# Bilinear field-pair interaction: per-pair weight matmul times the second field

A Trainium2 kernel in raw Bass, and a series of changes to it. Each change is traced through the code, then its result is given.

The kernel walks 32 batch tiles of 128 rows; each tile runs 30 units of field pairs over 31744 output columns, and the first and last tiles are peeled from a two-tile loop. ACT rounds `x` and `w` to float32r high parts, Pool and the Vector engine subtract to get the low parts, and the Tensor engine transposes field groups and multiplies twice, with high and low swapped, so that all four partial products accumulate in PSUM. The Vector engine multiplies each PSUM unit by the second field from `x_rows` into one of five `stage` slots, and SP stores it. In the first tile, `w` arrives in 31 chunks through five `w_raw` slots and stays in SBUF for all later tiles. Counting semaphores order the engines, chiefly these: `w_high_ready` and `w_low_ready` for chunks, `x_high_ready` and `x_low_ready` for splits, `group_turned` and `group_ready` for transposes, `unit_multiplied`, `unit_done` and `stored` for units.

## The reference

~~~python
import numpy as np
import jax
import jax.numpy as jnp
def _softmax(x, axis=-1):
    return jax.nn.softmax(x, axis=axis)
def _gelu(x):
    return jax.nn.gelu(x, approximate=True)
def _silu(x):
    return jax.nn.silu(x)
def _sigmoid(x):
    return jax.nn.sigmoid(x)
def _layernorm(x, axis=-1, eps=1e-5):
    m = jnp.mean(x, axis=axis, keepdims=True)
    v = jnp.var(x, axis=axis, keepdims=True)
    return (x - m) / jnp.sqrt(v + eps)
def _scatter_add(tgt, idx, src, axis=0):
    return tgt.at[idx].add(src)
def _segment_sum(src, seg, n):
    return jax.ops.segment_sum(src, seg, n)
kernel_name = 'mk_rec_standalone_d1_rec_724ae1'
def setup_inputs(seed: int = 0):
    np.random.seed(seed)
    _w = jnp.asarray
    def _rec_inputs():
        import jax
        import jax.numpy as jnp
        _rk = jax.random.key(seed)
        r_feature_emb = 7.22013e-05 + 1.00017 * jax.random.normal(jax.random.fold_in(_rk, 1), (4096, 32, 64), jnp.float32)
        return r_feature_emb
    r_feature_emb = _rec_inputs()
    def _L0_rec_setup():
        import jax, jax.numpy as jnp
        import numpy as np
        from itertools import combinations
        NUM_FIELDS = 32
        EMBED = 64
        PAIRS = np.array(list(combinations(range(NUM_FIELDS), 2)), dtype=np.int32)
        key = jax.random.key(seed)
        k1, k2 = jax.random.split(key)
        feature_emb = jax.random.normal(k1, (4096, NUM_FIELDS, EMBED), dtype=jnp.float32)
        W = jax.random.normal(k2, (PAIRS.shape[0], EMBED, EMBED), dtype=jnp.float32) * (1.0 / np.sqrt(EMBED))
        return {'feature_emb': feature_emb, 'W': W}
    _L0_rec_all = _L0_rec_setup()
    _L0_rec_in = {k: v for k, v in _L0_rec_all.items() if k in ('W', )}
    del _L0_rec_all
    return {
        "r_feature_emb": r_feature_emb,
        "L0_rec_W": _L0_rec_in["W"],
    }
def reference(r_feature_emb, L0_rec_W):
    import jax
    import jax.numpy as jnp
    def _L0_rec_ref(feature_emb, W):
        import jax, jax.numpy as jnp
        import numpy as np
        from itertools import combinations
        NUM_FIELDS = 32
        EMBED = 64
        PAIRS = np.array(list(combinations(range(NUM_FIELDS), 2)), dtype=np.int32)
        idx_i = jnp.asarray(PAIRS[:, 0])
        idx_j = jnp.asarray(PAIRS[:, 1])
        v_i = feature_emb[:, idx_i, :]
        v_j = feature_emb[:, idx_j, :]
        proj = jnp.einsum('bpe,pfe->bpf', v_i, W)
        return proj * v_j
    y = _L0_rec_ref(r_feature_emb, L0_rec_W)
    return y
_drawn_inputs = setup_inputs
def setup_inputs(seed=0):
    import zlib
    import numpy as np
    out = dict(_drawn_inputs(seed))
    spreads = {}
    factors = {}
    for name, (base, spread) in spreads.items():
        noise = np.random.default_rng([zlib.crc32(name.encode()), seed]).standard_normal(out[name].shape)
        drawn = base * np.exp(spread * noise) if base else spread * noise
        out[name] = jnp.asarray(drawn.astype(out[name].dtype))
    for name, factor in factors.items():
        out[name] = (out[name] * factor).astype(out[name].dtype)
    return out
~~~

## The kernel

This version passes the check below.

~~~python
from contextlib import ExitStack
import concourse.bass as bass
from concourse import mybir
F32 = mybir.dt.float32
F32R = mybir.dt.float32r
MULT = mybir.AluOpType.mult
SUBTRACT = mybir.AluOpType.subtract
NOT_EQUAL = mybir.AluOpType.not_equal
COPY = mybir.ActivationFunctionType.Copy
P = 128
BATCH, FIELDS, EMBED = 4096, 32, 64
TILES = BATCH // P
PAIRS = FIELDS * (FIELDS - 1) // 2
COLS = PAIRS * EMBED
BANK = 512
HALF = 512
CHUNK = 2 * HALF
CHUNKS = COLS // CHUNK
UNIT_PAIRS = 24
UNIT_COLS = UNIT_PAIRS * EMBED
PSUM_SLOTS = 2
STAGES = 5
RAW_SLOTS = 5
GROUPS = FIELDS // 2
TURN_SLOTS = 2
XT_SLOTS = 4
AHEAD_GROUP = 1
AHEAD_W = 2
CHUNKS_AT_ONCE = 2
SPLIT_LOWER_AT = 20
SPLIT_UPPER_AT = 1
def first_pair(i):
    return i * (FIELDS - 1) - i * (i - 1) // 2
def plan():
    units = []
    for i in range(FIELDS - 1):
        pairs = FIELDS - 1 - i
        if pairs > UNIT_PAIRS:
            first = (pairs + 1) // 2
            units += [[(i, i + 1, first)], [(i, i + 1 + first, pairs - first)]]
        elif sum(p[2] for p in units[-1]) + pairs <= UNIT_PAIRS and pairs < UNIT_PAIRS // 2 + 1:
            units[-1].append((i, i + 1, pairs))
        else:
            units.append([(i, i + 1, pairs)])
    start = [first_pair(u[0][0]) + u[0][1] - u[0][0] - 1 for u in units] + [PAIRS]
    return [(u, s * EMBED, (e - s) * EMBED) for u, s, e in zip(units, start, start[1:])]
UNITS = plan()
N = len(UNITS)
assert N % PSUM_SLOTS == 0 and N % STAGES == 0 and GROUPS % XT_SLOTS == 0
ROUNDS = N // STAGES
FIRST_UNIT_OF_GROUP = [min(u for u in range(N) for p in UNITS[u][0] if p[0] // 2 == g)
                       for g in range(GROUPS)]
LAST_UNIT_OF_GROUP = [max(u for u in range(N) for p in UNITS[u][0] if p[0] // 2 == g)
                      for g in range(GROUPS)]
FIRST_UNIT_OF_CHUNK = [max(u for u in range(N) if UNITS[u][1] <= k * CHUNK) for k in range(CHUNKS)]
LAST_CHUNK_OF_UNIT = [(UNITS[u][1] + UNITS[u][2] - 1) // CHUNK for u in range(N)]
def groups_asked_at(u):
    ahead, v = divmod(u + AHEAD_GROUP, N)
    return [(ahead, g) for g in range(GROUPS) if FIRST_UNIT_OF_GROUP[g] == v]
assert SPLIT_LOWER_AT >= FIRST_UNIT_OF_GROUP[GROUPS // 2 - 1] - AHEAD_GROUP
def groups_asked_before():
    return [g for g in range(GROUPS) if FIRST_UNIT_OF_GROUP[g] < AHEAD_GROUP]
def chunks_asked_at(u):
    return [k for k in range(CHUNKS_AT_ONCE, CHUNKS) if max(FIRST_UNIT_OF_CHUNK[k] - AHEAD_W, 0) == u]
def group_fields(g):
    return [i for i in (2 * g, 2 * g + 1) if i < FIELDS - 1]
def matmul_pieces(unit, start):
    pieces, col = [], 0
    for i, _, pairs in unit:
        end, stretches = col + pairs * EMBED, []
        while col < end:
            n = min(end, (col // BANK + 1) * BANK) - col
            stretches.append((col, start + col, n))
            col += n
        pieces.append((i, stretches))
    return pieces
def build(nc, x, wt, out):
    with ExitStack() as ctx:
        def sbuf(name, shape, dtype=F32):
            return ctx.enter_context(nc.sbuf_tensor(name, shape, dtype))
        def psum(name, cols):
            return ctx.enter_context(nc.psum_tensor(name, [P, cols], F32))
        def sem(name):
            return ctx.enter_context(nc.semaphore(name))
        w = sbuf("w", [P, COLS], F32R)
        w_raw = sbuf("w_raw", [P, RAW_SLOTS, HALF])
        x_rows = sbuf("x_rows", [P, 2, FIELDS * EMBED])
        x_parts = sbuf("x_parts", [P, FIELDS, 2, EMBED], F32R)
        x_turned = sbuf("x_turned", [P, XT_SLOTS, 2, 2, P], F32R)
        stage = sbuf("stage", [P, STAGES, UNIT_COLS])
        identity = sbuf("identity", [P, P])
        products = [psum(f"products{s}", UNIT_COLS) for s in range(PSUM_SLOTS)]
        turned = [psum(f"turned{s}", BANK)[:, 0:2 * P].rearrange("p (i b) -> p i b", i=2)
                  for s in range(TURN_SLOTS)]
        x_group0_landed = sem("x_group0_landed")
        x_landed = [sem(f"x_landed{s}") for s in range(2)]
        w_landed = [sem(f"w_landed{s}") for s in range(RAW_SLOTS)]
        identity_zeroed = sem("identity_zeroed")
        identity_ready = sem("identity_ready")
        w_high_ready = sem("w_high_ready")
        w_low_ready = sem("w_low_ready")
        x_high_ready = sem("x_high_ready")
        x_low_ready = sem("x_low_ready")
        group_turned = sem("group_turned")
        group_ready = sem("group_ready")
        unit_multiplied = sem("unit_multiplied")
        unit_done = sem("unit_done")
        stored = [sem(f"stored{s}") for s in range(STAGES)]
        block = ctx.enter_context(nc.Block())
        def over_tiles(engine, step):
            step(0, 0, True, False)
            with engine.Fori(0, (TILES - 2) // 2) as n:
                step(2 * n + 1, 1, False, False)
                step(2 * n + 2, 0, False, False)
            step(TILES - 1, 1, False, True)
        def x_landings(t, buffer):
            return (t - buffer) * 8 + 16
        def splits(t, half):
            return 2 * t + half + 2
        def fields_of(half):
            return half * FIELDS // 2, (half + 1) * FIELDS // 2
        @block.sync
        def _(sp):
            def load_x(t, buffer):
                sp.dma_start(x_rows[:, buffer, :], x[bass.ds(t * P, P), :]).then_inc(x_landed[buffer], 16)
            def load_w(k):
                if k >= RAW_SLOTS:
                    sp.wait_ge(w_low_ready, k - RAW_SLOTS + 1)
                sp.dma_start(w_raw[:, k % RAW_SLOTS, :], wt[:, k * HALF:(k + 1) * HALF]) \
                    .then_inc(w_landed[k % RAW_SLOTS], 16)
            def tile(t, buffer, first, last):
                for u, (_, start, cols) in enumerate(UNITS):
                    if first:
                        for k in chunks_loaded_at(u):
                            load_w(k)
                    sp.wait_ge(unit_done, t * N + u + 1)
                    sp.dma_start(out[bass.ds(t * P, P), start:start + cols], stage[:, u % STAGES, 0:cols]) \
                        .then_inc(stored[u % STAGES], 16)
                    if u == 0 and not last:
                        load_x(t + 1, 1 - buffer)
            def chunks_loaded_at(u):
                ks = chunks_asked_at(u)
                return [k + RAW_SLOTS for k in (ks if u else [*range(CHUNKS_AT_ONCE), *ks])
                        if k + RAW_SLOTS < CHUNKS]
            sp.dma_start(x_rows[:, 0, 0:2 * EMBED], x[0:P, 0:2 * EMBED]).then_inc(x_group0_landed, 16)
            load_w(0)
            sp.dma_start(x_rows[:, 0, 2 * EMBED:], x[0:P, 2 * EMBED:]).then_inc(x_landed[0], 16)
            for k in range(1, RAW_SLOTS):
                load_w(k)
            over_tiles(sp, tile)
            for s in range(STAGES):
                sp.wait_ge(stored[s], 16 * ROUNDS * TILES)
        @block.gpsimd
        def _(pool):
            nc.gpsimd.memset(identity[:, :], 0.0).then_inc(identity_zeroed, 1)
            pool.wait_ge(identity_zeroed, 1)
            nc.gpsimd.affine_select(out=identity[:, :], in_=identity[:, :], compare_op=NOT_EQUAL, fill=1.0,
                                    base=0, pattern=[[-1, P]], channel_multiplier=1).then_inc(identity_ready, 1)
            def split_low(buffer, a, b, highs):
                pool.wait_ge(x_high_ready, highs)
                nc.gpsimd.tensor_tensor(
                    x_parts[:, a:b, 1, :].bitcast(F32),
                    x_rows[:, buffer, a * EMBED:b * EMBED].rearrange("p (i e) -> p i e", e=EMBED),
                    x_parts[:, a:b, 0, :].bitcast(F32), SUBTRACT).then_inc(x_low_ready, 1)
            def tile(t, buffer, first, last):
                split_low(buffer, *fields_of(1), splits(t, 1))
                if not last:
                    split_low(1 - buffer, *fields_of(0), splits(t + 1, 0))
            split_low(0, 0, 2, 1)
            split_low(0, 2, FIELDS // 2, splits(0, 0))
            over_tiles(pool, tile)
        @block.scalar
        def _(act):
            def split_high(buffer, a, b):
                nc.scalar.activation(
                    x_parts[:, a:b, 0, :],
                    x_rows[:, buffer, a * EMBED:b * EMBED].rearrange("p (i e) -> p i e", e=EMBED),
                    COPY).then_inc(x_high_ready, 1)
            def split_high_half(t, buffer, half, first):
                act.wait_ge(x_landed[buffer], x_landings(t, buffer))
                if not first:
                    act.wait_ge(group_turned, (t - 1) * GROUPS + (half + 1) * GROUPS // 2)
                split_high(buffer, *fields_of(half))
            def evacuate(t, g, first):
                act.wait_ge(group_turned, t * GROUPS + g + 1)
                if not first:
                    behind, before = divmod(g - XT_SLOTS, GROUPS)
                    act.wait_ge(unit_multiplied, (t + behind) * N + LAST_UNIT_OF_GROUP[before] + 1)
                n = len(group_fields(g))
                high, low = slice(0, EMBED), slice(EMBED, P)
                for rows, swapped, source in ((slice(0, P), 0, slice(0, P)), (high, 1, low), (low, 1, high)):
                    nc.scalar.activation(x_turned[rows, g % XT_SLOTS, swapped, 0:n, :],
                                         turned[g % TURN_SLOTS][source, 0:n, :], COPY) \
                        .then_inc(group_ready, 1)
            def round_w(k):
                act.wait_ge(w_landed[k % RAW_SLOTS], 16 * (k // RAW_SLOTS + 1))
                for half in range(2):
                    rows = slice(half * EMBED, (half + 1) * EMBED)
                    c = k * CHUNK + half * HALF
                    nc.scalar.activation(w[rows, c:c + HALF], w_raw[rows, k % RAW_SLOTS, :], COPY) \
                        .then_inc(w_high_ready, 1)
            def tile(t, buffer, first, last):
                for u in range(N):
                    for ahead, g in groups_asked_at(u):
                        if not (last and ahead):
                            evacuate(t + ahead, g, first and not ahead and g < XT_SLOTS)
                    if first:
                        for k in chunks_asked_at(u):
                            round_w(k)
                    if u == SPLIT_UPPER_AT:
                        split_high_half(t, buffer, 1, first)
                    if u == SPLIT_LOWER_AT and not last:
                        split_high_half(t + 1, 1 - buffer, 0, False)
            act.wait_ge(x_group0_landed, 16)
            split_high(0, 0, 2)
            round_w(0)
            for g in groups_asked_before():
                evacuate(0, g, True)
            act.wait_ge(x_landed[0], x_landings(0, 0))
            split_high(0, 2, FIELDS // 2)
            for k in range(1, CHUNKS_AT_ONCE):
                round_w(k)
            over_tiles(act, tile)
        @block.tensor
        def _(pe):
            def transpose(t, g, first):
                if first and g == 0:
                    pe.wait_ge(x_low_ready, 1)
                elif g in (0, GROUPS // 2) or first and g == 1:
                    pe.wait_ge(x_low_ready, splits(t, g // (GROUPS // 2)))
                if not first or g >= TURN_SLOTS:
                    pe.wait_ge(group_ready, 3 * (t * GROUPS + g - TURN_SLOTS + 1))
                for n, i in enumerate(group_fields(g)):
                    parts = x_parts[:, i, :, :].bitcast(F32).rearrange("p s e -> p (s e)")
                    last = nc.tensor.transpose(turned[g % TURN_SLOTS][:, n, :], parts, identity[:, :])
                last.then_inc(group_turned, 1)
            def multiply(t, u, first):
                unit, start, _ = UNITS[u]
                for g in range(GROUPS):
                    if FIRST_UNIT_OF_GROUP[g] == u:
                        pe.wait_ge(group_ready, 3 * (t * GROUPS + g + 1))
                if first:
                    pe.wait_ge(w_low_ready, LAST_CHUNK_OF_UNIT[u] + 1)
                if not first or u >= PSUM_SLOTS:
                    pe.wait_ge(unit_done, t * N + u - PSUM_SLOTS + 1)
                slot = products[u % PSUM_SLOTS]
                for i, stretches in matmul_pieces(unit, start):
                    for swapped in range(2):
                        weights = x_turned[:, i // 2 % XT_SLOTS, swapped, i % 2, :]
                        for c, wc, n in stretches:
                            last = nc.tensor.matmul(slot[:, c:c + n], weights, w[:, wc:wc + n],
                                                    start=(swapped == 0), stop=(swapped == 1))
                last.then_inc(unit_multiplied, 1)
            def tile(t, buffer, first, last):
                for u in range(N):
                    for ahead, g in groups_asked_at(u):
                        if not (last and ahead):
                            transpose(t + ahead, g, first and not ahead)
                    multiply(t, u, first)
            pe.wait_ge(identity_ready, 1)
            for g in groups_asked_before():
                transpose(0, g, True)
            over_tiles(pe, tile)
        @block.vector
        def _(dve):
            def split_w_low(k):
                for half in range(2):
                    rows = slice(half * EMBED, (half + 1) * EMBED)
                    across = slice((1 - half) * EMBED, (2 - half) * EMBED)
                    c = k * CHUNK + half * HALF
                    dve.wait_ge(w_high_ready, 2 * k + half + 1)
                    last = nc.vector.tensor_tensor(w[across, c:c + HALF], w_raw[rows, k % RAW_SLOTS, :],
                                                   w[rows, c:c + HALF].bitcast(F32), SUBTRACT)
                last.then_inc(w_low_ready, 1)
            def tile(t, buffer, first, last):
                if first:
                    for k in range(CHUNKS_AT_ONCE):
                        split_w_low(k)
                    dve.wait_ge(x_group0_landed, 16)
                dve.wait_ge(x_landed[buffer], x_landings(t, buffer))
                for u, (unit, _, _) in enumerate(UNITS):
                    if first:
                        for k in chunks_asked_at(u):
                            split_w_low(k)
                    dve.wait_ge(unit_multiplied, t * N + u + 1)
                    if not first or u >= STAGES:
                        dve.wait_ge(stored[u % STAGES], (t * ROUNDS + u // STAGES) * 16)
                    col = 0
                    for _, j, pairs in unit:
                        n = pairs * EMBED
                        done = nc.vector.tensor_tensor(stage[:, u % STAGES, col:col + n],
                                                       products[u % PSUM_SLOTS][:, col:col + n],
                                                       x_rows[:, buffer, j * EMBED:j * EMBED + n], MULT)
                        col += n
                    done.then_inc(unit_done, 1)
            over_tiles(dve, tile)
def kernel(r_feature_emb, L0_rec_W):
    import numpy as np
    import concourse.bacc as bacc
    from concourse.bass_utils import run_bass_kernel_spmd
    x = np.ascontiguousarray(r_feature_emb).reshape(BATCH, FIELDS * EMBED)
    w = np.asarray(L0_rec_W).reshape(CHUNKS, 2, HALF, EMBED)
    wt = np.ascontiguousarray(w.transpose(1, 3, 0, 2)).reshape(P, COLS // 2)
    nc = bacc.Bacc("TRN2", target_bir_lowering=False, num_devices=1)
    x_dram = nc.dram_tensor("x", x.shape, F32, kind="ExternalInput").ap()
    wt_dram = nc.dram_tensor("wt", wt.shape, F32, kind="ExternalInput").ap()
    out_dram = nc.dram_tensor("out", (BATCH, COLS), F32, kind="ExternalOutput").ap()
    build(nc, x_dram, wt_dram, out_dram)
    result = run_bass_kernel_spmd(nc, [{"x": x, "wt": wt}], core_ids=[0])
    return result.results[0]["out"].reshape(BATCH, PAIRS, EMBED)
~~~

## The check

Each version is built for the chip and then run in the instruction-level simulator with its race detector on. The run must end, and the outputs must be finite and agree with the reference within bounds. A version can fail by a data race (a PSUM bank conflict among them), a semaphore race, a deadlock, NaN or inf, wrong values, a read of memory that it has not written, or a refusal by the build. The simulator fills memory that was never written with NaN and refuses most reads of bytes that still belong to an earlier tile.

## Change 1, to the kernel above

~~~diff
--- before.py
+++ after.py
@@ -24,8 +24,8 @@
 GROUPS = FIELDS // 2
 TURN_SLOTS = 2
 XT_SLOTS = 4
-AHEAD_GROUP = 1
-AHEAD_W = 2
+AHEAD_GROUP = 2
+AHEAD_W = 3
 CHUNKS_AT_ONCE = 2
 SPLIT_LOWER_AT = 20
 SPLIT_UPPER_AT = 1
@@ -97,8 +97,10 @@
         w_landed = [sem(f"w_landed{s}") for s in range(RAW_SLOTS)]
         identity_zeroed = sem("identity_zeroed")
         identity_ready = sem("identity_ready")
-        w_high_ready = sem("w_high_ready")
-        w_low_ready = sem("w_low_ready")
+        w_high0_ready = sem("w_high0_ready")
+        w_high1_ready = sem("w_high1_ready")
+        w_low0_ready = sem("w_low0_ready")
+        w_low1_ready = sem("w_low1_ready")
         x_high_ready = sem("x_high_ready")
         x_low_ready = sem("x_low_ready")
         group_turned = sem("group_turned")
@@ -115,6 +117,13 @@
             step(TILES - 1, 1, False, True)
         def x_landings(t, buffer):
             return (t - buffer) * 8 + 16
+        lower, upper = slice(0, EMBED), slice(EMBED, P)
+        def w_cols(k, half):
+            return slice(k * CHUNK + half * HALF, k * CHUNK + (half + 1) * HALF)
+        def wait_for_w(engine, k):
+            engine.wait_ge(w_low0_ready, k + 1)
+            engine.wait_ge(w_low1_ready, k + 1)
+            engine.wait_ge(w_high1_ready, 2 * (k + 1))
         def splits(t, half):
             return 2 * t + half + 2
         def fields_of(half):
@@ -125,7 +134,7 @@
                 sp.dma_start(x_rows[:, buffer, :], x[bass.ds(t * P, P), :]).then_inc(x_landed[buffer], 16)
             def load_w(k):
                 if k >= RAW_SLOTS:
-                    sp.wait_ge(w_low_ready, k - RAW_SLOTS + 1)
+                    wait_for_w(sp, k - RAW_SLOTS)
                 sp.dma_start(w_raw[:, k % RAW_SLOTS, :], wt[:, k * HALF:(k + 1) * HALF]) \
                     .then_inc(w_landed[k % RAW_SLOTS], 16)
             def tile(t, buffer, first, last):
@@ -162,13 +171,28 @@
                     x_parts[:, a:b, 1, :].bitcast(F32),
                     x_rows[:, buffer, a * EMBED:b * EMBED].rearrange("p (i e) -> p i e", e=EMBED),
                     x_parts[:, a:b, 0, :].bitcast(F32), SUBTRACT).then_inc(x_low_ready, 1)
-            def tile(t, buffer, first, last):
-                split_low(buffer, *fields_of(1), splits(t, 1))
-                if not last:
-                    split_low(1 - buffer, *fields_of(0), splits(t + 1, 0))
+            def split_w_low(k):
+                pool.wait_ge(w_high1_ready, 2 * k + 1)
+                nc.gpsimd.tensor_tensor(w[upper, w_cols(k, 1)], w_raw[upper, k % RAW_SLOTS, :],
+                                        w[upper, w_cols(k, 1)].bitcast(F32), SUBTRACT).then_inc(w_low1_ready, 1)
+            def split_w_lows(chunks, splits_before):
+                if chunks:
+                    pool.wait_ge(x_low_ready, splits_before)
+                    for k in chunks:
+                        split_w_low(k)
+                    pool.wait_ge(w_low1_ready, chunks[-1] + 1)
+            def tile(t, buffer, first, last):
+                for u in range(N):
+                    if first:
+                        split_w_lows(chunks_asked_at(u), splits(0, u > SPLIT_UPPER_AT) + (u > SPLIT_LOWER_AT))
+                    if u == SPLIT_UPPER_AT:
+                        split_low(buffer, *fields_of(1), splits(t, 1))
+                    if u == SPLIT_LOWER_AT and not last:
+                        split_low(1 - buffer, *fields_of(0), splits(t + 1, 0))
             split_low(0, 0, 2, 1)
+            split_w_lows([0], 1)
             split_low(0, 2, FIELDS // 2, splits(0, 0))
-            over_tiles(pool, tile)
+            split_w_lows([*range(1, CHUNKS_AT_ONCE)], splits(0, 0))
         @block.scalar
         def _(act):
             def split_high(buffer, a, b):
@@ -187,18 +211,16 @@
                     behind, before = divmod(g - XT_SLOTS, GROUPS)
                     act.wait_ge(unit_multiplied, (t + behind) * N + LAST_UNIT_OF_GROUP[before] + 1)
                 n = len(group_fields(g))
-                high, low = slice(0, EMBED), slice(EMBED, P)
-                for rows, swapped, source in ((slice(0, P), 0, slice(0, P)), (high, 1, low), (low, 1, high)):
+                for rows, swapped, source in ((slice(0, P), 0, slice(0, P)), (lower, 1, upper), (upper, 1, lower)):
                     nc.scalar.activation(x_turned[rows, g % XT_SLOTS, swapped, 0:n, :],
                                          turned[g % TURN_SLOTS][source, 0:n, :], COPY) \
                         .then_inc(group_ready, 1)
             def round_w(k):
                 act.wait_ge(w_landed[k % RAW_SLOTS], 16 * (k // RAW_SLOTS + 1))
-                for half in range(2):
-                    rows = slice(half * EMBED, (half + 1) * EMBED)
-                    c = k * CHUNK + half * HALF
-                    nc.scalar.activation(w[rows, c:c + HALF], w_raw[rows, k % RAW_SLOTS, :], COPY) \
-                        .then_inc(w_high_ready, 1)
+                raw = w_raw[:, k % RAW_SLOTS, :]
+                nc.scalar.activation(w[lower, w_cols(k, 0)], raw[lower, :], COPY).then_inc(w_high0_ready, 1)
+                nc.scalar.activation(w[upper, w_cols(k, 1)], raw[upper, :], COPY).then_inc(w_high1_ready, 1)
+                nc.scalar.activation(w[lower, w_cols(k, 1)], raw[upper, :], COPY).then_inc(w_high1_ready, 1)
             def tile(t, buffer, first, last):
                 for u in range(N):
                     for ahead, g in groups_asked_at(u):
@@ -240,7 +262,7 @@
                     if FIRST_UNIT_OF_GROUP[g] == u:
                         pe.wait_ge(group_ready, 3 * (t * GROUPS + g + 1))
                 if first:
-                    pe.wait_ge(w_low_ready, LAST_CHUNK_OF_UNIT[u] + 1)
+                    wait_for_w(pe, LAST_CHUNK_OF_UNIT[u])
                 if not first or u >= PSUM_SLOTS:
                     pe.wait_ge(unit_done, t * N + u - PSUM_SLOTS + 1)
                 slot = products[u % PSUM_SLOTS]
@@ -264,14 +286,9 @@
         @block.vector
         def _(dve):
             def split_w_low(k):
-                for half in range(2):
-                    rows = slice(half * EMBED, (half + 1) * EMBED)
-                    across = slice((1 - half) * EMBED, (2 - half) * EMBED)
-                    c = k * CHUNK + half * HALF
-                    dve.wait_ge(w_high_ready, 2 * k + half + 1)
-                    last = nc.vector.tensor_tensor(w[across, c:c + HALF], w_raw[rows, k % RAW_SLOTS, :],
-                                                   w[rows, c:c + HALF].bitcast(F32), SUBTRACT)
-                last.then_inc(w_low_ready, 1)
+                dve.wait_ge(w_high0_ready, k + 1)
+                nc.vector.tensor_tensor(w[upper, w_cols(k, 0)], w_raw[lower, k % RAW_SLOTS, :],
+                                        w[lower, w_cols(k, 0)].bitcast(F32), SUBTRACT).then_inc(w_low0_ready, 1)
             def tile(t, buffer, first, last):
                 if first:
                     for k in range(CHUNKS_AT_ONCE):
~~~

The change raises both lookaheads, splits the `w` semaphores by half, and gives the upper-half low split of `w` to Pool instead of the Vector engine. Two things are to be checked: whether Pool's stream issues every `x_low_ready` and `w_low1_ready` increment that `transpose` and `wait_for_w` await in all tiles, and whether `wait_for_w` covers every reader of a `w_raw` slot before `load_w` refills it.

Pool's stream ends with four calls: `split_low(0, 0, 2, 1)`, `split_w_lows([0], 1)`, `split_low(0, 2, FIELDS // 2, splits(0, 0))` and `split_w_lows([*range(1, CHUNKS_AT_ONCE)], splits(0, 0))`. The diff deletes `over_tiles(pool, tile)`, so the new `tile` body is defined and not called. Pool raises `x_low_ready` to 2 and `w_low1_ready` to 2, for chunks 0 and 1, and stops.

At unit 0 SP asks for chunks 5 to 8; `load_w(7)` runs `wait_for_w(sp, 2)` and parks on `w_low1_ready` 3. The Tensor engine multiplies units 0 and 1 and parks on the same 3 at unit 2, whose last chunk is 2. The Vector engine then waits for `unit_multiplied` 3. ACT reaches `round_w(7)` at unit 4 and waits for `w_landed[2]` 32, which is SP's blocked load. All four stand still. The missing `x_low_ready` 3 would matter only at group 8, asked at unit 21.

`wait_for_w` itself covers a slot: ACT's two upper reads by `w_high1_ready` 2(k+1), Pool's by `w_low1_ready`, the lower rows by `w_low0_ready`.

Verdict: it deadlocks.

Result: the version deadlocked.

~~~text
DeadlockException: Deadlock detected!
simulate(): machine quiescent with 23 timeline(s) still parked — deadlock:
  core 0 I-1471: parked on SemWait { wait: SyncWait { sync_type: semaphore, id: 113, ant_name: Some("w_low1_ready"), wait_mode: sem_ge_imm, wait_value: Some(3), wait_reg: None }, receive_overhead_ns: 12 }
  core 0 I-2854: parked on SemWait { wait: SyncWait { sync_type: semaphore, id: 118, ant_name: Some("unit_multiplied"), wait_mode: sem_ge_imm, wait_value: Some(3), wait_reg: None }, receive_overhead_ns: 7 }
  core 0 I-2856: parked on DeviceAcquire { device: Engine { engine: DVE, component: WAIT_STAGE }, role: OTHER, parts: DeviceParts { mask: 65535, mode: 0 } }
  core 0 I-2858: parked on DeviceAcquire { device: Engine { engine: DVE, component: WAIT_STAGE }, role: OTHER, parts: DeviceParts { mask: 65535, mode: 0 } }
[cut]
~~~

## Change 2, to the kernel above

~~~diff
--- before.py
+++ after.py
@@ -24,8 +24,8 @@
 GROUPS = FIELDS // 2
 TURN_SLOTS = 2
 XT_SLOTS = 4
-AHEAD_GROUP = 1
-AHEAD_W = 2
+AHEAD_GROUP = 2
+AHEAD_W = 3
 CHUNKS_AT_ONCE = 2
 SPLIT_LOWER_AT = 20
 SPLIT_UPPER_AT = 1
@@ -115,10 +115,6 @@
             step(TILES - 1, 1, False, True)
         def x_landings(t, buffer):
             return (t - buffer) * 8 + 16
-        def splits(t, half):
-            return 2 * t + half + 2
-        def fields_of(half):
-            return half * FIELDS // 2, (half + 1) * FIELDS // 2
         @block.sync
         def _(sp):
             def load_x(t, buffer):
@@ -139,13 +135,9 @@
                     if u == 0 and not last:
                         load_x(t + 1, 1 - buffer)
             def chunks_loaded_at(u):
-                ks = chunks_asked_at(u)
-                return [k + RAW_SLOTS for k in (ks if u else [*range(CHUNKS_AT_ONCE), *ks])
-                        if k + RAW_SLOTS < CHUNKS]
-            sp.dma_start(x_rows[:, 0, 0:2 * EMBED], x[0:P, 0:2 * EMBED]).then_inc(x_group0_landed, 16)
-            load_w(0)
-            sp.dma_start(x_rows[:, 0, 2 * EMBED:], x[0:P, 2 * EMBED:]).then_inc(x_landed[0], 16)
-            for k in range(1, RAW_SLOTS):
+                return [k + RAW_SLOTS for k in chunks_asked_at(u) if k + RAW_SLOTS < CHUNKS]
+            load_x(0, 0)
+            for k in range(RAW_SLOTS):
                 load_w(k)
             over_tiles(sp, tile)
             for s in range(STAGES):
@@ -156,31 +148,30 @@
             pool.wait_ge(identity_zeroed, 1)
             nc.gpsimd.affine_select(out=identity[:, :], in_=identity[:, :], compare_op=NOT_EQUAL, fill=1.0,
                                     base=0, pattern=[[-1, P]], channel_multiplier=1).then_inc(identity_ready, 1)
-            def split_low(buffer, a, b, highs):
-                pool.wait_ge(x_high_ready, highs)
+            def split_low(t, buffer, half):
+                a, b = half * FIELDS // 2, (half + 1) * FIELDS // 2
+                pool.wait_ge(x_high_ready, 2 * t + half + 1)
                 nc.gpsimd.tensor_tensor(
                     x_parts[:, a:b, 1, :].bitcast(F32),
                     x_rows[:, buffer, a * EMBED:b * EMBED].rearrange("p (i e) -> p i e", e=EMBED),
                     x_parts[:, a:b, 0, :].bitcast(F32), SUBTRACT).then_inc(x_low_ready, 1)
             def tile(t, buffer, first, last):
-                split_low(buffer, *fields_of(1), splits(t, 1))
+                split_low(t, buffer, 1)
                 if not last:
-                    split_low(1 - buffer, *fields_of(0), splits(t + 1, 0))
-            split_low(0, 0, 2, 1)
-            split_low(0, 2, FIELDS // 2, splits(0, 0))
+                    split_low(t + 1, 1 - buffer, 0)
+            split_low(0, 0, 0)
             over_tiles(pool, tile)
         @block.scalar
         def _(act):
-            def split_high(buffer, a, b):
+            def split_high(t, buffer, half, first):
+                a, b = half * FIELDS // 2, (half + 1) * FIELDS // 2
+                act.wait_ge(x_landed[buffer], x_landings(t, buffer))
+                if not first:
+                    act.wait_ge(group_turned, (t - 1) * GROUPS + (half + 1) * GROUPS // 2)
                 nc.scalar.activation(
                     x_parts[:, a:b, 0, :],
                     x_rows[:, buffer, a * EMBED:b * EMBED].rearrange("p (i e) -> p i e", e=EMBED),
                     COPY).then_inc(x_high_ready, 1)
-            def split_high_half(t, buffer, half, first):
-                act.wait_ge(x_landed[buffer], x_landings(t, buffer))
-                if not first:
-                    act.wait_ge(group_turned, (t - 1) * GROUPS + (half + 1) * GROUPS // 2)
-                split_high(buffer, *fields_of(half))
             def evacuate(t, g, first):
                 act.wait_ge(group_turned, t * GROUPS + g + 1)
                 if not first:
@@ -208,26 +199,18 @@
                         for k in chunks_asked_at(u):
                             round_w(k)
                     if u == SPLIT_UPPER_AT:
-                        split_high_half(t, buffer, 1, first)
+                        split_high(t, buffer, 1, first)
                     if u == SPLIT_LOWER_AT and not last:
-                        split_high_half(t + 1, 1 - buffer, 0, False)
-            act.wait_ge(x_group0_landed, 16)
-            split_high(0, 0, 2)
-            round_w(0)
+                        split_high(t + 1, 1 - buffer, 0, False)
+            split_high(0, 0, 0, True)
             for g in groups_asked_before():
                 evacuate(0, g, True)
-            act.wait_ge(x_landed[0], x_landings(0, 0))
-            split_high(0, 2, FIELDS // 2)
-            for k in range(1, CHUNKS_AT_ONCE):
-                round_w(k)
             over_tiles(act, tile)
         @block.tensor
         def _(pe):
             def transpose(t, g, first):
-                if first and g == 0:
-                    pe.wait_ge(x_low_ready, 1)
-                elif g in (0, GROUPS // 2) or first and g == 1:
-                    pe.wait_ge(x_low_ready, splits(t, g // (GROUPS // 2)))
+                if g == 0 or g == GROUPS // 2:
+                    pe.wait_ge(x_low_ready, 2 * t + (g > 0) + 1)
                 if not first or g >= TURN_SLOTS:
                     pe.wait_ge(group_ready, 3 * (t * GROUPS + g - TURN_SLOTS + 1))
                 for n, i in enumerate(group_fields(g)):
@@ -273,10 +256,6 @@
                                                    w[rows, c:c + HALF].bitcast(F32), SUBTRACT)
                 last.then_inc(w_low_ready, 1)
             def tile(t, buffer, first, last):
-                if first:
-                    for k in range(CHUNKS_AT_ONCE):
-                        split_w_low(k)
-                    dve.wait_ge(x_group0_landed, 16)
                 dve.wait_ge(x_landed[buffer], x_landings(t, buffer))
                 for u, (unit, _, _) in enumerate(UNITS):
                     if first:
~~~

The change raises both lookaheads, loads the first `x` tile in one DMA, splits it by halves, and removes the opening rounding and splitting of `w`. Two things are to be checked: whether every chunk from 0 up is still loaded, rounded and split so that `w_high_ready` and `w_low_ready` reach their awaited counts, and whether the `x_low_ready` thresholds in `transpose` match the increments of `split_low`.

`chunks_asked_at` still ranges from `CHUNKS_AT_ONCE`, which is 2. The removed lines held `round_w(0)`, `round_w(1)` and the Vector engine's opening `split_w_low` calls, so chunks 0 and 1 are loaded while the first chunk rounded is 2. ACT rounds chunks 2 and 3 at unit 0 and 4 at unit 1, bringing `w_high_ready` to 6. `split_w_low(2)` awaits 5 and 6, passes, and raises `w_low_ready` to 1. `multiply(0, 0)` awaits `LAST_CHUNK_OF_UNIT[0] + 1`, which is 1, and takes chunk 2's increment for chunk 0's. Its first matmul reads `w[:, 0:512]`, unwritten on every row.

Chunks 5 and 6 also lose their loads, because `chunks_loaded_at(0)` yields 7 and 8. That stops ACT only at `round_w(5)` on unit 2, and unit 0 needs no more than group 0 and `w_low_ready` 1, so the unwritten read comes first.

`split_low` raises `x_low_ready` to 2t+1 for the lower half and 2t+2 for the upper; `transpose` awaits exactly these at groups 0 and 8, so that place holds.

Verdict: it reads memory that it has not written, or goes out of bounds.

Result: the version read memory that it had not written, or went out of bounds.

~~~text
RuntimeError: Attempt to read data for sbuf tensor w (id: 6) accessed memory that's uninitialized
~~~

## Change 3, to the kernel above

~~~diff
--- before.py
+++ after.py
@@ -24,8 +24,8 @@
 GROUPS = FIELDS // 2
 TURN_SLOTS = 2
 XT_SLOTS = 4
-AHEAD_GROUP = 1
-AHEAD_W = 2
+AHEAD_GROUP = 2
+AHEAD_W = 3
 CHUNKS_AT_ONCE = 2
 SPLIT_LOWER_AT = 20
 SPLIT_UPPER_AT = 1
@@ -61,7 +61,7 @@
 def groups_asked_before():
     return [g for g in range(GROUPS) if FIRST_UNIT_OF_GROUP[g] < AHEAD_GROUP]
 def chunks_asked_at(u):
-    return [k for k in range(CHUNKS_AT_ONCE, CHUNKS) if max(FIRST_UNIT_OF_CHUNK[k] - AHEAD_W, 0) == u]
+    return [k for k in range(CHUNKS) if max(FIRST_UNIT_OF_CHUNK[k] - AHEAD_W, 0) == u]
 def group_fields(g):
     return [i for i in (2 * g, 2 * g + 1) if i < FIELDS - 1]
 def matmul_pieces(unit, start):
@@ -92,7 +92,6 @@
         products = [psum(f"products{s}", UNIT_COLS) for s in range(PSUM_SLOTS)]
         turned = [psum(f"turned{s}", BANK)[:, 0:2 * P].rearrange("p (i b) -> p i b", i=2)
                   for s in range(TURN_SLOTS)]
-        x_group0_landed = sem("x_group0_landed")
         x_landed = [sem(f"x_landed{s}") for s in range(2)]
         w_landed = [sem(f"w_landed{s}") for s in range(RAW_SLOTS)]
         identity_zeroed = sem("identity_zeroed")
@@ -115,10 +114,6 @@
             step(TILES - 1, 1, False, True)
         def x_landings(t, buffer):
             return (t - buffer) * 8 + 16
-        def splits(t, half):
-            return 2 * t + half + 2
-        def fields_of(half):
-            return half * FIELDS // 2, (half + 1) * FIELDS // 2
         @block.sync
         def _(sp):
             def load_x(t, buffer):
@@ -139,13 +134,9 @@
                     if u == 0 and not last:
                         load_x(t + 1, 1 - buffer)
             def chunks_loaded_at(u):
-                ks = chunks_asked_at(u)
-                return [k + RAW_SLOTS for k in (ks if u else [*range(CHUNKS_AT_ONCE), *ks])
-                        if k + RAW_SLOTS < CHUNKS]
-            sp.dma_start(x_rows[:, 0, 0:2 * EMBED], x[0:P, 0:2 * EMBED]).then_inc(x_group0_landed, 16)
-            load_w(0)
-            sp.dma_start(x_rows[:, 0, 2 * EMBED:], x[0:P, 2 * EMBED:]).then_inc(x_landed[0], 16)
-            for k in range(1, RAW_SLOTS):
+                return [k + RAW_SLOTS for k in chunks_asked_at(u) if k + RAW_SLOTS < CHUNKS]
+            load_x(0, 0)
+            for k in range(RAW_SLOTS):
                 load_w(k)
             over_tiles(sp, tile)
             for s in range(STAGES):
@@ -156,31 +147,30 @@
             pool.wait_ge(identity_zeroed, 1)
             nc.gpsimd.affine_select(out=identity[:, :], in_=identity[:, :], compare_op=NOT_EQUAL, fill=1.0,
                                     base=0, pattern=[[-1, P]], channel_multiplier=1).then_inc(identity_ready, 1)
-            def split_low(buffer, a, b, highs):
-                pool.wait_ge(x_high_ready, highs)
+            def split_low(t, buffer, half):
+                a, b = half * FIELDS // 2, (half + 1) * FIELDS // 2
+                pool.wait_ge(x_high_ready, 2 * t + half + 1)
                 nc.gpsimd.tensor_tensor(
                     x_parts[:, a:b, 1, :].bitcast(F32),
                     x_rows[:, buffer, a * EMBED:b * EMBED].rearrange("p (i e) -> p i e", e=EMBED),
                     x_parts[:, a:b, 0, :].bitcast(F32), SUBTRACT).then_inc(x_low_ready, 1)
             def tile(t, buffer, first, last):
-                split_low(buffer, *fields_of(1), splits(t, 1))
+                split_low(t, buffer, 1)
                 if not last:
-                    split_low(1 - buffer, *fields_of(0), splits(t + 1, 0))
-            split_low(0, 0, 2, 1)
-            split_low(0, 2, FIELDS // 2, splits(0, 0))
+                    split_low(t + 1, 1 - buffer, 0)
+            split_low(0, 0, 0)
             over_tiles(pool, tile)
         @block.scalar
         def _(act):
-            def split_high(buffer, a, b):
+            def split_high(t, buffer, half, first):
+                a, b = half * FIELDS // 2, (half + 1) * FIELDS // 2
+                act.wait_ge(x_landed[buffer], x_landings(t, buffer))
+                if not first:
+                    act.wait_ge(group_turned, (t - 1) * GROUPS + (half + 1) * GROUPS // 2)
                 nc.scalar.activation(
                     x_parts[:, a:b, 0, :],
                     x_rows[:, buffer, a * EMBED:b * EMBED].rearrange("p (i e) -> p i e", e=EMBED),
                     COPY).then_inc(x_high_ready, 1)
-            def split_high_half(t, buffer, half, first):
-                act.wait_ge(x_landed[buffer], x_landings(t, buffer))
-                if not first:
-                    act.wait_ge(group_turned, (t - 1) * GROUPS + (half + 1) * GROUPS // 2)
-                split_high(buffer, *fields_of(half))
             def evacuate(t, g, first):
                 act.wait_ge(group_turned, t * GROUPS + g + 1)
                 if not first:
@@ -208,26 +198,18 @@
                         for k in chunks_asked_at(u):
                             round_w(k)
                     if u == SPLIT_UPPER_AT:
-                        split_high_half(t, buffer, 1, first)
+                        split_high(t, buffer, 1, first)
                     if u == SPLIT_LOWER_AT and not last:
-                        split_high_half(t + 1, 1 - buffer, 0, False)
-            act.wait_ge(x_group0_landed, 16)
-            split_high(0, 0, 2)
-            round_w(0)
+                        split_high(t + 1, 1 - buffer, 0, False)
+            split_high(0, 0, 0, True)
             for g in groups_asked_before():
                 evacuate(0, g, True)
-            act.wait_ge(x_landed[0], x_landings(0, 0))
-            split_high(0, 2, FIELDS // 2)
-            for k in range(1, CHUNKS_AT_ONCE):
-                round_w(k)
             over_tiles(act, tile)
         @block.tensor
         def _(pe):
             def transpose(t, g, first):
-                if first and g == 0:
-                    pe.wait_ge(x_low_ready, 1)
-                elif g in (0, GROUPS // 2) or first and g == 1:
-                    pe.wait_ge(x_low_ready, splits(t, g // (GROUPS // 2)))
+                if g == 0 or g == GROUPS // 2:
+                    pe.wait_ge(x_low_ready, 2 * t + (g > 0) + 1)
                 if not first or g >= TURN_SLOTS:
                     pe.wait_ge(group_ready, 3 * (t * GROUPS + g - TURN_SLOTS + 1))
                 for n, i in enumerate(group_fields(g)):
@@ -273,10 +255,6 @@
                                                    w[rows, c:c + HALF].bitcast(F32), SUBTRACT)
                 last.then_inc(w_low_ready, 1)
             def tile(t, buffer, first, last):
-                if first:
-                    for k in range(CHUNKS_AT_ONCE):
-                        split_w_low(k)
-                    dve.wait_ge(x_group0_landed, 16)
                 dve.wait_ge(x_landed[buffer], x_landings(t, buffer))
                 for u, (unit, _, _) in enumerate(UNITS):
                     if first:
~~~

The change raises both lookaheads, loads and splits the first `x` tile without a separate group 0, and lets `chunks_asked_at` schedule chunks from 0. Two things are to be checked: whether `chunks_asked_at` and `chunks_loaded_at` keep `round_w`, `split_w_low` and `load_w` in matching order without a circular wait, and whether the renumbered `x_high_ready` and `x_low_ready` thresholds cover every field read from `x_parts`.

`chunks_asked_at(0)` is now [0, 1, 2, 3], followed by 4 at unit 1, 5 at unit 2, and so on to 29 and 30 at unit 25. ACT and the Vector engine walk this same list, so `w_high_ready` 2k+2 and `w_low_ready` k+1 mean chunk k. SP loads 0 to 4 first, then k+5 at the unit of k, behind `w_low_ready` k+1; at unit 0 the awaited 1 to 4 come from splits that precede any `unit_multiplied` wait. The tightest chunk, 5, is loaded at unit 0 and rounded at unit 2. Groups 13 to 15 are evacuated at unit 27; the last awaits `unit_multiplied` 29 within the tile. Unit 28 needs no group past 12, and the next tile's group 0, transposed just before it, needs evacuations through group 14, which await at most 28. No wait closes on itself.

`load_x(0, 0)` brings all 2048 columns and raises `x_landed[0]` to 16, which ACT awaits. Each half of 16 fields raises `x_high_ready` once, then `x_low_ready` once: 2t+1 lower, 2t+2 upper. `transpose` awaits these at groups 0 and 8; groups 1 to 7 read fields below 16 and groups 9 to 15 those above, later on the same queue. Rewrites wait for `group_turned`.

Verdict: it passes the check.

Result: the version passed the check.

## Change 4, to the kernel above

~~~diff
--- before.py
+++ after.py
@@ -24,8 +24,8 @@
 GROUPS = FIELDS // 2
 TURN_SLOTS = 2
 XT_SLOTS = 4
-AHEAD_GROUP = 1
-AHEAD_W = 2
+AHEAD_GROUP = 2
+AHEAD_W = 3
 CHUNKS_AT_ONCE = 2
 SPLIT_LOWER_AT = 20
 SPLIT_UPPER_AT = 1
@@ -97,8 +97,10 @@
         w_landed = [sem(f"w_landed{s}") for s in range(RAW_SLOTS)]
         identity_zeroed = sem("identity_zeroed")
         identity_ready = sem("identity_ready")
-        w_high_ready = sem("w_high_ready")
-        w_low_ready = sem("w_low_ready")
+        w_high0_ready = sem("w_high0_ready")
+        w_high1_ready = sem("w_high1_ready")
+        w_low0_ready = sem("w_low0_ready")
+        w_low1_ready = sem("w_low1_ready")
         x_high_ready = sem("x_high_ready")
         x_low_ready = sem("x_low_ready")
         group_turned = sem("group_turned")
@@ -115,6 +117,13 @@
             step(TILES - 1, 1, False, True)
         def x_landings(t, buffer):
             return (t - buffer) * 8 + 16
+        lower, upper = slice(0, EMBED), slice(EMBED, P)
+        def w_cols(k, half):
+            return slice(k * CHUNK + half * HALF, k * CHUNK + (half + 1) * HALF)
+        def wait_for_w(engine, k):
+            engine.wait_ge(w_low0_ready, k + 1)
+            engine.wait_ge(w_low1_ready, k + 1)
+            engine.wait_ge(w_high1_ready, 2 * (k + 1))
         def splits(t, half):
             return 2 * t + half + 2
         def fields_of(half):
@@ -125,7 +134,7 @@
                 sp.dma_start(x_rows[:, buffer, :], x[bass.ds(t * P, P), :]).then_inc(x_landed[buffer], 16)
             def load_w(k):
                 if k >= RAW_SLOTS:
-                    sp.wait_ge(w_low_ready, k - RAW_SLOTS + 1)
+                    wait_for_w(sp, k - RAW_SLOTS)
                 sp.dma_start(w_raw[:, k % RAW_SLOTS, :], wt[:, k * HALF:(k + 1) * HALF]) \
                     .then_inc(w_landed[k % RAW_SLOTS], 16)
             def tile(t, buffer, first, last):
@@ -156,18 +165,18 @@
             pool.wait_ge(identity_zeroed, 1)
             nc.gpsimd.affine_select(out=identity[:, :], in_=identity[:, :], compare_op=NOT_EQUAL, fill=1.0,
                                     base=0, pattern=[[-1, P]], channel_multiplier=1).then_inc(identity_ready, 1)
-            def split_low(buffer, a, b, highs):
-                pool.wait_ge(x_high_ready, highs)
+            def split_low(t, buffer, half):
+                a, b = half * FIELDS // 2, (half + 1) * FIELDS // 2
+                pool.wait_ge(x_high_ready, 2 * t + half + 1)
                 nc.gpsimd.tensor_tensor(
                     x_parts[:, a:b, 1, :].bitcast(F32),
                     x_rows[:, buffer, a * EMBED:b * EMBED].rearrange("p (i e) -> p i e", e=EMBED),
                     x_parts[:, a:b, 0, :].bitcast(F32), SUBTRACT).then_inc(x_low_ready, 1)
             def tile(t, buffer, first, last):
-                split_low(buffer, *fields_of(1), splits(t, 1))
+                split_low(t, buffer, 1)
                 if not last:
-                    split_low(1 - buffer, *fields_of(0), splits(t + 1, 0))
-            split_low(0, 0, 2, 1)
-            split_low(0, 2, FIELDS // 2, splits(0, 0))
+                    split_low(t + 1, 1 - buffer, 0)
+            split_low(0, 0, 0)
             over_tiles(pool, tile)
         @block.scalar
         def _(act):
@@ -187,18 +196,16 @@
                     behind, before = divmod(g - XT_SLOTS, GROUPS)
                     act.wait_ge(unit_multiplied, (t + behind) * N + LAST_UNIT_OF_GROUP[before] + 1)
                 n = len(group_fields(g))
-                high, low = slice(0, EMBED), slice(EMBED, P)
-                for rows, swapped, source in ((slice(0, P), 0, slice(0, P)), (high, 1, low), (low, 1, high)):
+                for rows, swapped, source in ((slice(0, P), 0, slice(0, P)), (lower, 1, upper), (upper, 1, lower)):
                     nc.scalar.activation(x_turned[rows, g % XT_SLOTS, swapped, 0:n, :],
                                          turned[g % TURN_SLOTS][source, 0:n, :], COPY) \
                         .then_inc(group_ready, 1)
             def round_w(k):
                 act.wait_ge(w_landed[k % RAW_SLOTS], 16 * (k // RAW_SLOTS + 1))
-                for half in range(2):
-                    rows = slice(half * EMBED, (half + 1) * EMBED)
-                    c = k * CHUNK + half * HALF
-                    nc.scalar.activation(w[rows, c:c + HALF], w_raw[rows, k % RAW_SLOTS, :], COPY) \
-                        .then_inc(w_high_ready, 1)
+                raw = w_raw[:, k % RAW_SLOTS, :]
+                nc.scalar.activation(w[lower, w_cols(k, 0)], raw[lower, :], COPY).then_inc(w_high0_ready, 1)
+                nc.scalar.activation(w[upper, w_cols(k, 1)], raw[upper, :], COPY).then_inc(w_high1_ready, 1)
+                nc.scalar.activation(w[lower, w_cols(k, 1)], raw[upper, :], COPY).then_inc(w_high1_ready, 1)
             def tile(t, buffer, first, last):
                 for u in range(N):
                     for ahead, g in groups_asked_at(u):
@@ -240,7 +247,7 @@
                     if FIRST_UNIT_OF_GROUP[g] == u:
                         pe.wait_ge(group_ready, 3 * (t * GROUPS + g + 1))
                 if first:
-                    pe.wait_ge(w_low_ready, LAST_CHUNK_OF_UNIT[u] + 1)
+                    wait_for_w(pe, LAST_CHUNK_OF_UNIT[u])
                 if not first or u >= PSUM_SLOTS:
                     pe.wait_ge(unit_done, t * N + u - PSUM_SLOTS + 1)
                 slot = products[u % PSUM_SLOTS]
@@ -264,14 +271,9 @@
         @block.vector
         def _(dve):
             def split_w_low(k):
-                for half in range(2):
-                    rows = slice(half * EMBED, (half + 1) * EMBED)
-                    across = slice((1 - half) * EMBED, (2 - half) * EMBED)
-                    c = k * CHUNK + half * HALF
-                    dve.wait_ge(w_high_ready, 2 * k + half + 1)
-                    last = nc.vector.tensor_tensor(w[across, c:c + HALF], w_raw[rows, k % RAW_SLOTS, :],
-                                                   w[rows, c:c + HALF].bitcast(F32), SUBTRACT)
-                last.then_inc(w_low_ready, 1)
+                dve.wait_ge(w_high0_ready, k + 1)
+                nc.vector.tensor_tensor(w[upper, w_cols(k, 0)], w_raw[lower, k % RAW_SLOTS, :],
+                                        w[lower, w_cols(k, 0)].bitcast(F32), SUBTRACT).then_inc(w_low0_ready, 1)
             def tile(t, buffer, first, last):
                 if first:
                     for k in range(CHUNKS_AT_ONCE):
~~~

The change raises both lookaheads, splits the `w` semaphores by half, makes ACT write three `w` copies per chunk, and rewrites Pool's `split_low` to work by halves. Two things are to be checked: whether `w_low1_ready` reaches each count that `wait_for_w` awaits, and whether `split_low`'s `x_high_ready` thresholds and `x_low_ready` increments agree with ACT's split of group 0 and with `splits`.

`wait_for_w(pe, 0)` awaits `w_low1_ready` 1, and so does `load_w(5)`. For `w`, `round_w` raises `w_high0_ready` and `w_high1_ready`, the Vector engine raises `w_low0_ready`, and Pool's stream raises only the identity semaphores and `x_low_ready`. The count stays 0 and unit 0 cannot multiply. The Tensor engine meets that wait behind `group_ready` 3, which needs Pool's first split, and SP's park ends nothing, so the second place is met first.

ACT raises `x_high_ready` to 1 after `split_high(0, 0, 2)`, having awaited only `x_group0_landed`: 128 columns. Pool's `split_low(0, 0, 0)` awaits that 1, then reads columns 0 to 1023 of `x_rows`. Columns 128 onward come in a separate DMA of 983,040 bytes, issued after `load_w(0)` and signalling `x_landed[0]`. The Trainium skill's page "DMA: Bandwidth & Descriptors" says only the full 16 means all data landed, and the `x_high_ready` 1 that Pool awaits is raised before ACT awaits `x_landed[0]`. `x_rows` is read partly unwritten. The next operand is partly unwritten too: `x_parts` fields 2 to 15 are rounded after `evacuate(0, 0)`, itself behind this split.

Verdict: it reads memory that it has not written, or goes out of bounds.

Result: the version read memory that it had not written, or went out of bounds.

~~~text
RuntimeError: Attempt to read data for sbuf tensor x_rows (id: 8) accessed memory that's partially uninitialized
~~~

## Change 5, to the kernel above

~~~diff
--- before.py
+++ after.py
@@ -139,13 +139,9 @@
                     if u == 0 and not last:
                         load_x(t + 1, 1 - buffer)
             def chunks_loaded_at(u):
-                ks = chunks_asked_at(u)
-                return [k + RAW_SLOTS for k in (ks if u else [*range(CHUNKS_AT_ONCE), *ks])
-                        if k + RAW_SLOTS < CHUNKS]
-            sp.dma_start(x_rows[:, 0, 0:2 * EMBED], x[0:P, 0:2 * EMBED]).then_inc(x_group0_landed, 16)
-            load_w(0)
-            sp.dma_start(x_rows[:, 0, 2 * EMBED:], x[0:P, 2 * EMBED:]).then_inc(x_landed[0], 16)
-            for k in range(1, RAW_SLOTS):
+                return [k + RAW_SLOTS for k in chunks_asked_at(u) if k + RAW_SLOTS < CHUNKS]
+            load_x(0, 0)
+            for k in range(RAW_SLOTS):
                 load_w(k)
             over_tiles(sp, tile)
             for s in range(STAGES):
~~~

The change replaces the two-part load of the first `x` tile with one `load_x(0, 0)` and shortens `chunks_loaded_at` to follow `chunks_asked_at` alone. Two things are to be checked: whether `x_group0_landed` receives the 16 increments that the Scalar and Vector engines await, and whether every chunk that `round_w` awaits through `w_landed` is issued by `load_w`.

`load_x(0, 0)` ends with `.then_inc(x_landed[buffer], 16)`, so the whole first tile is counted on `x_landed[0]`. The deleted `sp.dma_start` of columns `0:2 * EMBED` was the line that raised `x_group0_landed`, which now stays at 0. ACT's stream opens with `act.wait_ge(x_group0_landed, 16)` and parks there, before any split or rounding.

The rest follows from that. `x_high_ready` stays 0, so Pool parks in `split_low(0, 0, 2, 1)` on 1. `x_low_ready` stays 0, so the Tensor engine parks in `transpose(0, 0, True)` on 1. `round_w(0)` is behind ACT's wait, so the Vector engine parks in `split_w_low(0)` on `w_high_ready` 1. `w_low_ready` stays 0, and SP, whose `chunks_loaded_at(0)` is now [7], parks in `load_w(7)` on 3. All five engines wait.

At the second place, `chunks_asked_at` starts at 2, so SP issues 0 to 4 and then 7 onward; chunks 5 and 6 have no load, and `round_w(5)` awaits `w_landed[0]` 32. That fault lies at ACT's unit 3, far behind its opening wait.

Verdict: it deadlocks.

Result: the version deadlocked.

~~~text
DeadlockException: Deadlock detected!
simulate(): machine quiescent with 29 timeline(s) still parked — deadlock:
  core 0 I-1395: parked on DeviceAcquire { device: Engine { engine: PE, component: WAIT_STAGE }, role: OTHER, parts: DeviceParts { mask: 65535, mode: 0 } }
  core 0 I-1395: parked on SemWait { wait: SyncWait { sync_type: semaphore, id: 113, ant_name: Some("x_low_ready"), wait_mode: sem_ge_imm, wait_value: Some(1), wait_reg: None }, receive_overhead_ns: 29 }
  core 0 I-1396: parked on DeviceAcquire { device: Engine { engine: PE, component: WAIT_STAGE }, role: OTHER, parts: DeviceParts { mask: 65535, mode: 0 } }
  core 0 I-1398: parked on DeviceAcquire { device: Engine { engine: PE, component: WAIT_STAGE }, role: OTHER, parts: DeviceParts { mask: 65535, mode: 0 } }
[cut]
~~~

## Change 6, to the kernel above

~~~diff
--- before.py
+++ after.py
@@ -24,8 +24,8 @@
 GROUPS = FIELDS // 2
 TURN_SLOTS = 2
 XT_SLOTS = 4
-AHEAD_GROUP = 1
-AHEAD_W = 2
+AHEAD_GROUP = 2
+AHEAD_W = 3
 CHUNKS_AT_ONCE = 2
 SPLIT_LOWER_AT = 20
 SPLIT_UPPER_AT = 1
@@ -97,8 +97,10 @@
         w_landed = [sem(f"w_landed{s}") for s in range(RAW_SLOTS)]
         identity_zeroed = sem("identity_zeroed")
         identity_ready = sem("identity_ready")
-        w_high_ready = sem("w_high_ready")
-        w_low_ready = sem("w_low_ready")
+        w_high0_ready = sem("w_high0_ready")
+        w_high1_ready = sem("w_high1_ready")
+        w_low0_ready = sem("w_low0_ready")
+        w_low1_ready = sem("w_low1_ready")
         x_high_ready = sem("x_high_ready")
         x_low_ready = sem("x_low_ready")
         group_turned = sem("group_turned")
@@ -115,6 +117,13 @@
             step(TILES - 1, 1, False, True)
         def x_landings(t, buffer):
             return (t - buffer) * 8 + 16
+        lower, upper = slice(0, EMBED), slice(EMBED, P)
+        def w_cols(k, half):
+            return slice(k * CHUNK + half * HALF, k * CHUNK + (half + 1) * HALF)
+        def wait_for_w(engine, k):
+            engine.wait_ge(w_low0_ready, k + 1)
+            engine.wait_ge(w_low1_ready, k + 1)
+            engine.wait_ge(w_high1_ready, 2 * (k + 1))
         def splits(t, half):
             return 2 * t + half + 2
         def fields_of(half):
@@ -125,7 +134,7 @@
                 sp.dma_start(x_rows[:, buffer, :], x[bass.ds(t * P, P), :]).then_inc(x_landed[buffer], 16)
             def load_w(k):
                 if k >= RAW_SLOTS:
-                    sp.wait_ge(w_low_ready, k - RAW_SLOTS + 1)
+                    wait_for_w(sp, k - RAW_SLOTS)
                 sp.dma_start(w_raw[:, k % RAW_SLOTS, :], wt[:, k * HALF:(k + 1) * HALF]) \
                     .then_inc(w_landed[k % RAW_SLOTS], 16)
             def tile(t, buffer, first, last):
@@ -162,12 +171,28 @@
                     x_parts[:, a:b, 1, :].bitcast(F32),
                     x_rows[:, buffer, a * EMBED:b * EMBED].rearrange("p (i e) -> p i e", e=EMBED),
                     x_parts[:, a:b, 0, :].bitcast(F32), SUBTRACT).then_inc(x_low_ready, 1)
-            def tile(t, buffer, first, last):
-                split_low(buffer, *fields_of(1), splits(t, 1))
-                if not last:
-                    split_low(1 - buffer, *fields_of(0), splits(t + 1, 0))
+            def split_w_low(k):
+                pool.wait_ge(w_high1_ready, 2 * k + 1)
+                nc.gpsimd.tensor_tensor(w[upper, w_cols(k, 1)], w_raw[upper, k % RAW_SLOTS, :],
+                                        w[upper, w_cols(k, 1)].bitcast(F32), SUBTRACT).then_inc(w_low1_ready, 1)
+            def split_w_lows(chunks, splits_before):
+                if chunks:
+                    pool.wait_ge(x_low_ready, splits_before)
+                    for k in chunks:
+                        split_w_low(k)
+                    pool.wait_ge(w_low1_ready, chunks[-1] + 1)
+            def tile(t, buffer, first, last):
+                for u in range(N):
+                    if first:
+                        split_w_lows(chunks_asked_at(u), splits(0, u > SPLIT_UPPER_AT) + (u > SPLIT_LOWER_AT))
+                    if u == SPLIT_UPPER_AT:
+                        split_low(buffer, *fields_of(1), splits(t, 1))
+                    if u == SPLIT_LOWER_AT and not last:
+                        split_low(1 - buffer, *fields_of(0), splits(t + 1, 0))
             split_low(0, 0, 2, 1)
+            split_w_lows([0], 1)
             split_low(0, 2, FIELDS // 2, splits(0, 0))
+            split_w_lows([*range(1, CHUNKS_AT_ONCE)], splits(0, 0))
             over_tiles(pool, tile)
         @block.scalar
         def _(act):
@@ -187,18 +212,16 @@
                     behind, before = divmod(g - XT_SLOTS, GROUPS)
                     act.wait_ge(unit_multiplied, (t + behind) * N + LAST_UNIT_OF_GROUP[before] + 1)
                 n = len(group_fields(g))
-                high, low = slice(0, EMBED), slice(EMBED, P)
-                for rows, swapped, source in ((slice(0, P), 0, slice(0, P)), (high, 1, low), (low, 1, high)):
+                for rows, swapped, source in ((slice(0, P), 0, slice(0, P)), (lower, 1, upper), (upper, 1, lower)):
                     nc.scalar.activation(x_turned[rows, g % XT_SLOTS, swapped, 0:n, :],
                                          turned[g % TURN_SLOTS][source, 0:n, :], COPY) \
                         .then_inc(group_ready, 1)
             def round_w(k):
                 act.wait_ge(w_landed[k % RAW_SLOTS], 16 * (k // RAW_SLOTS + 1))
-                for half in range(2):
-                    rows = slice(half * EMBED, (half + 1) * EMBED)
-                    c = k * CHUNK + half * HALF
-                    nc.scalar.activation(w[rows, c:c + HALF], w_raw[rows, k % RAW_SLOTS, :], COPY) \
-                        .then_inc(w_high_ready, 1)
+                raw = w_raw[:, k % RAW_SLOTS, :]
+                nc.scalar.activation(w[lower, w_cols(k, 0)], raw[lower, :], COPY).then_inc(w_high0_ready, 1)
+                nc.scalar.activation(w[upper, w_cols(k, 1)], raw[upper, :], COPY).then_inc(w_high1_ready, 1)
+                nc.scalar.activation(w[lower, w_cols(k, 1)], raw[upper, :], COPY).then_inc(w_high1_ready, 1)
             def tile(t, buffer, first, last):
                 for u in range(N):
                     for ahead, g in groups_asked_at(u):
@@ -240,7 +263,7 @@
                     if FIRST_UNIT_OF_GROUP[g] == u:
                         pe.wait_ge(group_ready, 3 * (t * GROUPS + g + 1))
                 if first:
-                    pe.wait_ge(w_low_ready, LAST_CHUNK_OF_UNIT[u] + 1)
+                    wait_for_w(pe, LAST_CHUNK_OF_UNIT[u])
                 if not first or u >= PSUM_SLOTS:
                     pe.wait_ge(unit_done, t * N + u - PSUM_SLOTS + 1)
                 slot = products[u % PSUM_SLOTS]
@@ -264,14 +287,9 @@
         @block.vector
         def _(dve):
             def split_w_low(k):
-                for half in range(2):
-                    rows = slice(half * EMBED, (half + 1) * EMBED)
-                    across = slice((1 - half) * EMBED, (2 - half) * EMBED)
-                    c = k * CHUNK + half * HALF
-                    dve.wait_ge(w_high_ready, 2 * k + half + 1)
-                    last = nc.vector.tensor_tensor(w[across, c:c + HALF], w_raw[rows, k % RAW_SLOTS, :],
-                                                   w[rows, c:c + HALF].bitcast(F32), SUBTRACT)
-                last.then_inc(w_low_ready, 1)
+                dve.wait_ge(w_high0_ready, k + 1)
+                nc.vector.tensor_tensor(w[upper, w_cols(k, 0)], w_raw[lower, k % RAW_SLOTS, :],
+                                        w[lower, w_cols(k, 0)].bitcast(F32), SUBTRACT).then_inc(w_low0_ready, 1)
             def tile(t, buffer, first, last):
                 if first:
                     for k in range(CHUNKS_AT_ONCE):
~~~

The change raises both lookaheads, splits the `w` semaphores by half, and interleaves upper-half low splits of `w` with Pool's `x` splits. Two things are to be checked: whether the `x_low_ready` counts in `split_w_lows` and Pool's order fit ACT's order without a circular wait, and whether `wait_for_w` covers every write of `w` and every read of `w_raw` for its chunk.

ACT's order is `split_high(0, 0, 2)`, chunk 0, `evacuate(0, 0)`, fields 2 to 15, chunk 1, chunks 2 and 3 at unit 0, chunk 4 and then the upper half at unit 1, with the next lower half at unit 20. Pool follows the same sequence. `split_w_lows` awaits `x_low_ready` 1, then 2 through unit 1, 3 through unit 20 and 4 beyond, each count raised by a Pool split issued earlier. ACT depends on Pool through transposes: `evacuate(0, 0)` needs `x_low_ready` 1, Pool's first split; group 8, at unit 21, needs 3, from unit 1. ACT also depends on Pool through SP: the load of chunk k+5 needs Pool's split of chunk k, which both orders place before the rounding of chunk k+5. Groups 13 to 15, at unit 27, await `unit_multiplied` up to 29. Unit 28 needs no group past 12, and the next tile's group 0, transposed just before it, needs evacuations through group 14, which await at most 28. No circle forms.

The Trainium skill's page "PSUM — Partial Sum Buffer" calls ScalarE's queue strict FIFO, so `w_high1_ready` 2k+1 marks chunk k's upper copy and 2k+2 its lower copy. `wait_for_w` awaits 2k+2, Pool's in-place subtract and the Vector engine's, which follows `w_high0_ready`. All four quarters of `w` and all five reads of the `w_raw` slot are finished.

Verdict: it passes the check.

Result: the version passed the check.
